# A change to a kernel

A Trainium2 kernel in raw Bass. Each change is traced through the code before it is run; then its result is given, and at the end why.

## The inputs

The reference program's inputs, by name, type and shape:

~~~text
x: float32 [8, 128, 128]
ctx_1024: float32 [8, 128, 128]
L0_attn_in_proj_w: float32 [512, 128]
L0_attn_conv_w: float32 [256, 1, 4]
L0_attn_conv_bias: float32 [256]
L0_attn_x_proj_w: float32 [40, 256]
L0_attn_dt_proj_w: float32 [256, 8]
L0_attn_dt_proj_bias: float32 [256]
L0_attn_A_log: float32 [256, 16]
L0_attn_D_skip: float32 [256]
L0_attn_convb_w: float32 [256, 1, 4]
L0_attn_convb_bias: float32 [256]
L0_attn_x_proj_b_w: float32 [40, 256]
L0_attn_dt_proj_b_w: float32 [256, 8]
L0_attn_dt_proj_b_bias: float32 [256]
L0_attn_A_b_log: float32 [256, 16]
L0_attn_D_b_skip: float32 [256]
L0_attn_out_proj_w: float32 [128, 256]
L0_xattn_Wq: float32 [128, 128]
L0_xattn_Wk: float32 [128, 128]
L0_xattn_Wv: float32 [128, 128]
L0_xattn_Wo: float32 [128, 128]
L0_ffn_gate_w: float32 [128, 8]
L0_ffn_w1: float32 [8, 128, 512]
L0_ffn_w2: float32 [8, 512, 128]
~~~

## The kernel

This version passes the check below. Parts that the changes do not touch are left out, as marked.

~~~python
from contextlib import ExitStack
import concourse.bass as bass
from concourse import mybir
F32 = mybir.dt.float32
BF16 = mybir.dt.bfloat16
U32 = mybir.dt.uint32
ALU = mybir.AluOpType
ACT = mybir.ActivationFunctionType
AX = mybir.AxisListType
P = 128
BANK = 512
EPS = 1e-5
def decoder_layer_kernel(nc, x, ctx_1024, in_proj_w, conv_w, conv_bias, x_proj_w, dt_proj_w, dt_proj_bias,
                         A_log, D_skip, convb_w, convb_bias, x_proj_b_w, dt_proj_b_w, dt_proj_b_bias,
                         A_b_log, D_b_skip, out_proj_w, Wq, Wk, Wv, Wo, gate_w, w1, w2, out):
    B, S, D = x.shape
    T = B * S
    TH = T // 2
    HB = B // 2
    DI = in_proj_w.shape[0] // 2
    NH = DI // P
    N = A_log.shape[1]
    R = dt_proj_w.shape[1]
    K = conv_w.shape[2]
    PAD = K - 1
    SP = S + 2 * PAD
    QUAD = 32
    B0, C0 = QUAD - N, 2 * QUAD - N
    XM = 3 * QUAD + R + 1
    VB = 2
    PAIRS = (B - VB) // 2
    RING = 4
    STEPS = 2 * N
    DA_BANKS, HT_BANK, Y_BANK = 3, 3, 5
    HEADS = 16
    DH = D // HEADS
    GH = 4
    CH = 8
    PARTS = {"A": (0, 2), "B": (2, 4), "C": (4, 8)}
    ROUTES = ((0, B // 2), (B // 2, B))
    E = gate_w.shape[1]
    F = w1.shape[2]
    FC = F // P
    CAP = 160
    EXTRA = CAP - P
    PER_B = P // EXTRA
    SLOTS = E * CAP
    ST = SLOTS // P
    ROW = D + 2
    SCALE = float(DH) ** -0.5
    assert S == P and D == P and TH == BANK and NH == 2 and CH * S == 2 * BANK
    d_slots = nc.dram_tensor("dispatched_tokens", (SLOTS, ROW), F32).ap()
    out_rows = out.rearrange("b s d -> (b s) d")
    d_b = nc.dram_tensor("b_rows", (2, N, T), F32).ap()
    with ExitStack() as ctx:
        def sb(name, shape, dt=F32):
            return ctx.enter_context(nc.sbuf_tensor(name, shape, dt))
        def sem(name):
            return ctx.enter_context(nc.semaphore(name))
        bank = ctx.enter_context(nc.psum_tensor("bank", [P, 8, BANK], F32))
# ... lines 61 to 95 left out
        arena = sb("arena", [P, 12, T])
        head_mask = sb("head_mask", [P, GH])
        k_maskT = sb("k_maskT", [P, B, GH, S])
        k_flat = k_maskT[:, :, :, :].rearrange("p b j k -> p (b j k)")
        v_pad = delta[:, :, :, :].rearrange("p a h t -> p (a h t)").rearrange("p (b h e) -> p b h e", b=B, h=HEADS)
        x1 = x_tok
        x2 = rows[:, :, :].rearrange("p a t -> p (a t)")[:, 0:B * ROW].rearrange("p (b d) -> p b d", d=ROW)
# ... lines 103 to 111 left out
        rmax = sb("rmax", [P, 2, CH])
        inv_sum = sb("inv_sum", [P, HEADS])
        route = sb("route", [P, 3, B, E])
        route_b = sb("route_b", [P, 8, B])
# ... lines 116 to 153 left out
        y_tile = arena[:, 6:8, :].rearrange("p a t -> p (a t)")[:, 0:ST * D].rearrange("p (j d) -> p j d", d=D)
        res3 = arena[:, 10:12, :].rearrange("p a t -> p (a t)")[:, 0:ST * D].rearrange("p (j d) -> p j d", d=D)
        y_alone = uT[:, 1, 0, :].rearrange("p (b d) -> p b d", b=B)
        mamba_in = [(conv_w, conv_bias, x_proj_w, dt_proj_w, dt_proj_bias, A_log, D_skip),
                    (convb_w, convb_bias, x_proj_b_w, dt_proj_b_w, dt_proj_b_bias, A_b_log, D_b_skip)]
        def col(vec, h):
            return vec_cols[:, NH * vec + h:NH * vec + h + 1]
        x_in, win_in, small_in, wout_in = sem("x_in"), sem("win_in"), sem("small_in"), sem("wout_in")
        conv_w_in, small_gp_in = sem("conv_w_in"), sem("small_gp_in")
        ctx_in, attn_w_in, moe_w_in = sem("ctx_in"), sem("attn_w_in"), sem("moe_w_in")
        full = [sem(f"bank{i}_full") for i in range(8)]
        read = [sem(f"bank{i}_read") for i in range(8)]
        dve, act, pool = sem("dve_steps"), sem("act_steps"), sem("pool_steps")
        ident_ok, consts_ok, dtw_ok, pads_ok = sem("ident_ok"), sem("consts_ok"), sem("dtw_ok"), sem("pads_ok")
        wk_ok, diag_ok, head_mask_ok = sem("wk_ok"), sem("diag_ok"), sem("head_mask_ok")
        b_rows_out, a_exp, a_ok = sem("b_rows_out"), sem("a_exp"), sem("a_ok")
        xpad_ok, conv_ok, silu_ok = sem("xproj_pad_ok"), sem("conv_ok"), sem("silu_ok")
        one_rows_ok, abs_ok, exp_abs_ok = sem("one_rows_ok"), sem("abs_ok"), sem("exp_abs_ok")
        rest_ok, log_ok, delta_ok = sem("rest_ok"), sem("log_ok"), sem("delta_ok")
        du_ok, edge_ok = sem("du_ok"), sem("edge_ok")
        b_in = [sem(f"b_row_in{k}") for k in range(RING)]
        dA_ok, dBx_ok, scanned = sem("dA_ok"), sem("dBx_ok"), sem("scanned")
        turned, acc_ok, part_ok, added = sem("turned"), sem("acc_ok"), sem("y_part_ok"), sem("added")
        var_ok, rstd_ok, x1_ok, x2_ok = sem("var_ok"), sem("rstd_ok"), sem("x1_ok"), sem("x2_ok")
        exp_ok = sem("exp_ok")
        av_half = sem("av_half")
        v_zero = sem("v_zero")
        masks_ok = sem("k_masks_ok")
        gate_d, gate_exp, route_mask = sem("gate_shifted"), sem("gate_exp"), sem("route_mask")
        slots_ok, zero_ok = sem("slots_ok"), sem("zero_ok")
        dispatched = [sem("first_batches_dispatched")] + [sem(f"batch{b}_dispatched") for b in range(B // 2, B)]
        LOADS = ((E, ST), (0, 1), (1, 2), (2, 4), (4, E))
        xe_in = [sem(f"xe_in{k}") for k in range(len(LOADS))]
        alone_ok, alone_out, stored = sem("alone_ok"), sem("alone_out"), sem("stored")
        token_ok, tile_var_ok = sem("token_ok"), sem("tile_var_ok")
        tile_std_ok, tile_ok = sem("tile_std_ok"), sem("tile_ok")
        centre_ok, std_ok = sem("centre_ok"), sem("std_ok")
        DONE = [j for e in range(E) for j in ((e, E + e // PER_B) if e % PER_B == PER_B - 1 else (e,))]
        plan = [("xT0", 0), ("xT1", 1), ("winT", 2), ("wkT0", 3), ("xi0", 5), ("xi1", 6), ("xproj", 7), ("dtw", 2)]
        plan += [("u0_0", 0), ("wkT1", 4), ("u0_1", 1), ("x0_0", 5), ("x0_1", 6), ("qkv", 3), ("woutT", 4)]
        plan += [(f"d0{h}{th}", 2 * h + th) for h in range(NH) for th in range(2)]
        plan += [("u1_0", 4), ("u1_1", 5), ("z00", 6), ("z01", 7), ("z10", 0), ("z11", 1)]
        plan += [("x1_0", 2), ("x1_1", 3), ("c0", 0), ("d100", 5), ("d101", 6), ("d110", 7), ("d111", 4), ("c1", 1), ("skip", 3)]
        plan += [("ctxT0", 5), ("ctxT1", 6), ("k0", 5), ("k1", 6)]
        scan_from = len(plan)
        plan += [(f"y{p}", Y_BANK + p) for p in range(PAIRS)]
        plan += [("yTA", 0), ("oA", 1), ("yTB", 2), ("oB", 1), ("x1TA", 0), ("v0", 5), ("qA", 2), ("centred", 6)]
        plan += [("s0", 0, 2), ("s1", 2, 2), ("yTC0", 7), ("yTC1", 6)]
        BETWEEN = {1: [("x1TB", 6), ("oC", 7), ("qB", 6)], 3: [("v1", 7)], 4: [("x1TC", 7)], 5: [("qC", 7)]}
        for i in range(2 * B):
            if 1 <= i < 2 * B - 1:
                plan += [(f"s{i + 1}", 2 * ((i + 1) % 2), 2)]
            plan += BETWEEN.get(i, [])
            if i % 2 == 1 and i >= 5:
                plan += [(f"avq{i // 2 - 2}", 7)]
            if i % 2 == 0 and i >= 6:
                plan += [(f"oT{i // 2 - 3}", 7)]
            if i >= 1:
                plan += [(f"pT{i - 1}", 4, 2)]
            if i % 2 == 0 and i >= 2:
                plan += [(f"av{i // 2 - 1}", 6)]
            if i % 2 == 0 and i >= 6:
                plan += [(f"wo{i // 2 - 3}", 7)]
        plan += [("raw0", 0), ("logits0", 1), (f"oT{B - 3}", 7), (f"pT{2 * B - 1}", 4, 2), (f"av{B - 1}", 6), ("count0", 2)]
        plan += [(f"avq{B - 2}", 3), (f"avq{B - 1}", 0), (f"wo{B - 3}", 7), (f"oT{B - 2}", 1), (f"oT{B - 1}", 2)]
        plan += [(f"wo{B - 2}", 3), (f"wo{B - 1}", 4), ("raw1", 5), ("raw2", 6), ("logits1", 1), ("count1", 2)]
        plan += [("xeX", 5), ("xeT0", 0), ("xeT1", 7)]
        for e in range(E + 2):
            plan += [(f"h{e}", 1 + 2 * (e % 2), 2)] if e < E else []
            plan += [(f"xeT{e + 2}", 0)] if e < E - 2 else []
            plan += [(f"eoT{e - 1}", 5)] if 1 <= e <= E else []
            plan += [(f"eo{DONE[n]}", 6 + n % 2) for n in range(len(DONE)) if DONE[n] == e - 2 or DONE[n] >= E and DONE[n - 1] == e - 2]
        where, before, holder, uses = {}, {}, [None] * 8, [0] * 8
        for n, (name, i, *width) in enumerate(plan):
            if n == scan_from:
                held_at_scan, holder = list(holder), [None] * Y_BANK + holder[Y_BANK:]
            banks = range(i, i + (width or [1])[0])
            where[name] = (i, uses[i])
            before[name] = sorted({holder[k] for k in banks} - {None})
            uses[i] += 1
            for k in banks:
                holder[k] = name
        def wait_read(eng, name):
            i, n = where[name]
            eng.wait_ge(read[i], n + 1)
        def to_fill(pe, name):
            for old in before[name]:
                wait_read(pe, old)
            return bank[:, where[name][0], :]
        def filled(name, last):
            last.then_inc(full[where[name][0]], 1)
        def to_read(eng, name):
            i, n = where[name]
            eng.wait_ge(full[i], n + 1)
            return bank[:, i, :]
        def was_read(name, last):
            last.then_inc(read[where[name][0]], 1)
        TILES = [(h, q) for q in range(2) for h in range(NH)]
        def half(th):
            return slice(TH * th, TH * th + TH)
        def group(g):
            return slice(HB * g, HB * g + HB)
        def tiles(ap, n):
            return ap.rearrange("p (a c) -> p a c", a=n)
        def hT(g, b):
            return bank[:, HT_BANK + (b // 2) % 2, DI * (b % 2):DI * (b % 2) + DI]
        def scans_of(g, h):
            return 4 * g + 2 + h + 1
        def pairs_of(g, b):
            return HB * g + b // 2 + 1
        def sums_of(g, b):
            return VB * g + b + 1
        def parts_of(g, b):
            return (B - VB) * g + b - VB + 1
        def adds_of(g, p):
            return PAIRS * g + p + 1
# ... lines 270 to 318 left out
            def link(ins):
                steps[0] += 1
                ins.then_inc(pool, 1)
                gp.wait_ge(pool, steps[0])
# ... lines 323 to 357 left out
            def add_log_1(h):
                for th in range(2):
                    wait_read(gp, f"d1{h}{th}")
                gp.wait_ge(log_ok, NH + h + 1)
                gp.tensor_tensor(delta[:, 1, h, :], delta[:, 1, h, :], soft[1][h][1], ALU.add).then_inc(delta_ok, 1)
            def weigh_u1(h):
                gp.wait_ge(delta_ok, NH + h + 1)
                gp.tensor_tensor(du[:, 1, h, :], delta[:, 1, h, :], uT[:, 1, h, :], ALU.mult).then_inc(du_ok, 1)
            def dbx_step(g, dr):
                gp.wait_ge(b_in[g % RING], 16 * (g // RING + 1))
                if g == 1:
                    for h in range(NH):
                        for th in range(2):
                            wait_read(gp, f"d1{h}{th}")
                for h in range(NH):
                    gp.wait_ge(du_ok, NH * dr + h + 1)
                    if g >= 2:
                        gp.wait_ge(scanned, scans_of(g - 2, h))
                    gp.tensor_tensor(dBx[g % 2][h], du[:, dr, h, :], b_bc[:, g % RING, :], ALU.mult).then_inc(dBx_ok, 1)
# ... lines 377 to 382 left out
            def rstd_of(norm, g, first, last):
                gp.wait_ge(var_ok, B * norm + last)
                link(gp.tensor_scalar(rstd[:, first:last], moments[:, first:last, 1], EPS, None, ALU.add))
                gp.tensor_tensor(rstd[:, first:last], rstd[:, first:last], neg_half[:, first:last],
                                 ALU.pow).then_inc(rstd_ok, 1)
# ... lines 388 to 415 left out
        def _(sc):
            def evacuate(name, dst, rearranged=lambda ap: ap, func=ACT.Copy, **how):
                was_read(name, sc.activation(dst, rearranged(to_read(sc, name)), func, **how))
# ... lines 419 to 429 left out
            def silu_first(dr, th):
                evacuate(f"u{dr}_{th}", uT[:, dr, 0, half(th)], func=ACT.Silu, bias=col(dr, 0))
            def silu_second(dr, th):
                sc.wait_ge(conv_ok, 2 * dr + th + 1)
                sc.activation(uT[:, dr, 1, half(th)], u_pre[:, dr, half(th)], ACT.Silu,
                              bias=col(dr, 1)).then_inc(silu_ok, 1)
            def copy_rows(dr, th):
                src = to_read(sc, f"x{dr}_{th}")
                sc.wait_ge(one_rows_ok, 1)
                last = sc.activation(rows[0:XM, dr, half(th)], src[0:XM, :], ACT.Identity, bias=one_rows[0:XM, :])
                was_read(f"x{dr}_{th}", last)
            def exp_abs(dr, h):
                e, _ = soft[dr][h]
                for th in range(2):
                    sc.activation(e[:, half(th)], to_read(sc, f"d{dr}{h}{th}"), ACT.Abs).then_inc(abs_ok, 1)
                sc.wait_ge(abs_ok, 2 * NH * dr + 2 * h + 2)
                sc.activation(e, e, ACT.Exp, scale=-1.0).then_inc(exp_abs_ok, 1)
            def log_one_plus(dr, h):
                e, _ = soft[dr][h]
                sc.wait_ge(exp_abs_ok, NH * dr + h + 1)
                sc.activation(delta[:, dr, h, :], e, ACT.Ln, bias=1.0).then_inc(log_ok, 1)
            def silu_z(q):
                h, th = q // 2, q % 2
                evacuate(f"z{h}{th}", szT[:, h, half(th)], func=ACT.Silu)
# ... lines 454 to 501 left out
            def weigh(g, b):
                dr, n, p = g // N, g % N, (b - VB) // 2
                sc.wait_ge(turned, pairs_of(g, b))
                if g >= 1:
                    sc.wait_ge(added, adds_of(g - 1, p))
                at = DI * (b % 2)
                sc.activation(y_part[:, p, at:at + DI], hT(g, b), ACT.Copy,
                              scale=c_col[:, dr, b, n:n + 1]).then_inc(part_ok, 1)
# ... lines 510 to 530 left out
            def mask_keys(g, j):
                sc.activation(k_maskT[:, group(g), j, :], tiles(kT[:, half(g)], HB), ACT.Copy,
                              scale=head_mask[:, j:j + 1]).then_inc(masks_ok, 1)
            def copy_v(g):
                evacuate(f"v{g}", v_pad[:, group(g), :, 0:DH].rearrange("p b h e -> p (b h) e"),
                         lambda ap: tiles(ap, HB * HEADS))
            def copy_part(kind, name, dst):
                first, last = PARTS[name]
                evacuate(f"{kind}{name}", dst[:, S * first:S * last], lambda ap: ap[:, 0:S * (last - first)])
            sc.wait_ge(dBx_ok, NH * STEPS)
            sc.wait_ge(head_mask_ok, 1)
            for g in range(2):
                wait_read(sc, f"k{g}")
            for j in range(GH):
                mask_keys(0, j)
            for b in (4, 5, 6, 7):
# ... lines 547 to 553 left out
            def route_exp(g):
                bs = slice(*ROUTES[g])
                sc.wait_ge(gate_d, g + 1)
                sc.activation(route[:, 1, bs, :], route[:, 0, bs, :], ACT.Exp).then_inc(gate_exp, 1)
            def copy_probs(c):
                to_read(sc, f"pT{c}")
                if c >= 2:
                    if c % 2:
                        to_read(sc, f"av{c // 2 - 1}")
                    else:
                        sc.wait_ge(av_half, c // 2)
                was_read(f"pT{c}", sc.activation(probT[c % 2].rearrange("p h k -> p (h k)"),
                                                 bank[:, 4:6, :].rearrange("p a t -> p (a t)"), ACT.Copy))
            def copy_values(b):
                if b >= 2:
                    to_read(sc, f"avq{b - 2}")
                evacuate(f"av{b}", avT[b % 2])
            def copy_out(b):
                if b >= 2:
                    to_read(sc, f"wo{b - 2}")
                evacuate(f"oT{b}", oT[b % 2], lambda ap: ap[:, 0:S])
            for i in range(2 * B):
# ... lines 576 to 587 left out
                if i < 2:
                    for j in (2 * i, 2 * i + 1):
                        mask_keys(1, j)
                if i % 2 == 1 and i >= 3:
                    copy_values(i // 2 - 1)
                if i == 3:
                    copy_v(1)
                if i % 2 == 1 and i >= 5:
                    copy_out(i // 2 - 2)
            copy_probs(2 * B - 1)
# ... lines 598 to 608 left out
            def root_of_tile(n):
                j = DONE[n]
                sc.wait_ge(tile_var_ok, n + 1)
                sc.activation(tile_std[:, j:j + 1], tile_moments[:, j, 1:2], ACT.Sqrt, bias=eps[:, :]).then_inc(tile_std_ok, 1)
            def copy_xe(e):
                evacuate(f"xeT{e}", xeT[:, e, 0:P], lambda ap: ap[:, 0:P])
            copy_xe(0)
            copy_xe(1)
            for e in range(E):
# ... lines 618 to 625 left out
                for n in range(len(DONE)):
                    if DONE[n] < E and DONE[n] == e - 2 or DONE[n] >= E and DONE[n - 1] == e - 2:
                        root_of_tile(n)
            for n in range(len(DONE)):
# ... lines 630 to 632 left out
        def _(pe):
            def turn(dst, src):
                return pe.transpose(dst, src, ident[0:src.shape[0], 0:src.shape[0]])
            def turn_group(name, sources):
                dst = to_fill(pe, name)
                for n, src in enumerate(sources):
                    last = turn(dst[0:src.shape[1], src.shape[0] * n:src.shape[0] * (n + 1)], src)
                filled(name, last)
            def keep_busy(k, times):
                for _ in range(times):
                    turn(bank[:, k, 0:P], ident[:, :])
# ... lines 644 to 650 left out
            def turn_taps(dr):
                pe.wait_ge(wk_ok, K * (dr + 1))
                turn_group(f"wkT{dr}", [wk[:, dr, k, :] for k in range(K)])
# ... lines 654 to 656 left out
            def project_in(name, c, th):
                dst = to_fill(pe, name)
                filled(name, pe.matmul(dst, winT[:, c, :], xT[:, group(th), PAD:PAD + S], start=True, stop=True))
            for th in range(2):
                wait_read(pe, f"xT{th}")
                project_in(f"xi{th}", 1, th)
            def conv(dr, th):
                wait_read(pe, f"wkT{dr}")
                dst = to_fill(pe, f"u{dr}_{th}")
                for k in range(K):
                    off = k if dr == 0 else 2 * PAD - k
                    last = pe.matmul(dst, wkT[:, dr, k, :], xT[:, group(th), off:off + S],
                                     start=(k == 0), stop=(k == K - 1))
                filled(f"u{dr}_{th}", last)
            pe.wait_ge(small_in, 16 * 6)
            dst = to_fill(pe, "xproj")
            RX = R + 2 * N
            for j in range(2 * NH):
                turn(dst[:, RX * j:RX * (j + 1)], xproj[:, j // NH, P * (j % NH):P * (j % NH) + P])
            filled("xproj", turn(dst[:, 256:256 + 4 * NH], vec_rows[:, :]))
            pe.wait_ge(dtw_ok, 1)
            turn_group("dtw", [dtw[:, j // NH, j % NH, :] for j in range(2 * NH)])
# ... lines 679 to 681 left out
            def project_rows(dr, th):
                wait_read(pe, f"u{dr}_{th}")
                pe.wait_ge(silu_ok, 2 * dr + th + 1)
                dst = to_fill(pe, f"x{dr}_{th}")
                for h in range(NH):
                    last = pe.matmul(dst[0:XM, :], xprojT[:, dr, h, :], uT[:, dr, h, half(th)],
                                     start=(h == 0), stop=(h == NH - 1))
                filled(f"x{dr}_{th}", last)
            def turn_c(dr):
                dst = to_fill(pe, f"c{dr}")
                for b in range(B):
                    last = pe.transpose(dst[:, QUAD * b:QUAD * b + QUAD], rows[QUAD:2 * QUAD, dr, S * b:S * b + S],
                                        ident[QUAD:2 * QUAD, QUAD:2 * QUAD])
                filled(f"c{dr}", last)
            def project_delta(dr, j):
                h, th = j // 2, j % 2
                dst = to_fill(pe, f"d{dr}{h}{th}")
                filled(f"d{dr}{h}{th}", pe.matmul(dst, dtT[QUAD * j:QUAD * j + R + 1, dr, h, :],
                                                  rows[QUAD * j:QUAD * j + R + 1, dr, half(th)], start=True, stop=True))
            def skip(dst, first, dr, fresh):
                for n in range(2 * NH):
                    b, h = first + n // NH, n % NH
                    last = pe.matmul(dst[:, P * n:P * n + P], uT[:, dr, h, S * b:S * b + S], diag_d[:, dr, h, :],
                                     start=(n == 0 and fresh), stop=False, skip_group_check=True)
                return last
            wait_read(pe, "xproj")
# ... lines 708 to 731 left out
            pe.wait_ge(diag_ok, 1)
            dst = to_fill(pe, "skip")
            skip(dst, 0, 0, True)
            filled("skip", skip(dst, 0, 1, False))
            def turn_pair(g, b):
                if g == 0 and b < 4:
                    wait_read(pe, held_at_scan[HT_BANK + b // 2])
                elif b < 4:
# ... lines 740 to 748 left out
            def add_part(g, p):
                if g == 0:
                    to_fill(pe, f"y{p}")
                pe.wait_ge(part_ok, parts_of(g, VB + 2 * p + 1))
                last = pe.matmul(bank[:, Y_BANK + p, :], ident[:, :], y_part[:, p, :], start=(g == 0), stop=False,
                                 skip_group_check=True)
                if g < STEPS - 1:
                    last.then_inc(added, 1)
                else:
                    filled(f"y{p}", last)
            pe.wait_ge(ctx_in, 16)
            for g in range(2):
                turn_group(f"ctxT{g}", [ctx_tok[:, b, :] for b in range(HB * g, HB * g + HB)])
            wait_read(pe, "qkv")
            for g in range(2):
                wait_read(pe, f"ctxT{g}")
                filled(f"k{g}", pe.matmul(to_fill(pe, f"k{g}"), qkvoT[:, 1, :], ctxT[:, half(g)], start=True, stop=True))
            wait_read(pe, "d110")
            keep_busy(where["d110"][0], 26)
            for g in range(STEPS):
# ... lines 769 to 779 left out
                for b in (4, 6):
                    turn_pair(g, b)
                if 2 <= g < 2 + 4 * PAIRS and g % 2 == 0:
                    at = g // 2 - 1
                    skip(bank[:, Y_BANK + at // 2, :], VB + 2 * (at // 2), at % 2, False)
                add_part(g, 0)
            def y_rows(b, h):
                if b < VB:
                    return acc[:, b, P * h:P * h + P]
                return y_sb[:, (b - VB) // 2, DI * (b % 2) + P * h:DI * (b % 2) + P * h + P]
            def project_y(name):
                first, last_b = PARTS[name]
                for turned_y in ([f"yT{name}"] if name != "C" else ["yTC0", "yTC1"]):
                    wait_read(pe, turned_y)
                dst = to_fill(pe, f"o{name}")
                for b in range(first, last_b):
                    for h in range(NH):
                        last = pe.matmul(dst[:, D * (b - first):D * (b - first) + D], yzT[:, h, S * b:S * b + S],
                                         woutT[:, h, :], start=(h == 0), stop=(h == NH - 1))
                filled(f"o{name}", last)
            def turn_x1(name):
                first, last_b = PARTS[name]
                pe.wait_ge(x1_ok, last_b)
                turn_group(f"x1T{name}", [x1[:, b, :] for b in range(first, last_b)])
            def queries(name):
                first, last_b = PARTS[name]
                wait_read(pe, f"x1T{name}")
                dst = to_fill(pe, f"q{name}")
                filled(f"q{name}", pe.matmul(dst[:, 0:S * (last_b - first)], qkvoT[:, 0, :], x1T[:, S * first:S * last_b],
                                             start=True, stop=True))
            def values(g, batches):
                dst = to_fill(pe, f"v{g}") if batches[0] == 0 else bank[:, where[f"v{g}"][0], :]
                for b in batches:
                    t0 = TH * g + S * b
                    last = pe.matmul(dst[:, D * b:D * b + D], ctxT[:, t0:t0 + S], qkvoT[:, 2, :],
                                     start=True, stop=True)
                if batches[-1] == HB - 1:
                    filled(f"v{g}", last)
            last_g = STEPS - 1
            add_part(last_g - 1, 1)
            for b in range(VB):
                pe.wait_ge(acc_ok, sums_of(last_g, b))
            turn_group("yTA", [y_rows(b, h) for h in range(NH) for b in range(*PARTS["A"])])
            add_part(last_g - 1, 2)
            add_part(last_g, 0)
            wait_read(pe, "woutT")
            pe.wait_ge(scanned, 4 * STEPS)
            project_y("A")
            for b in (4, 6):
                turn_pair(last_g, b)
            wait_read(pe, "y0")
            turn_group("yTB", [y_rows(b, h) for h in range(NH) for b in range(*PARTS["B"])])
            add_part(last_g, 1)
            project_y("B")
            turn_x1("A")
            values(0, (0, 1))
            queries("A")
            values(0, (2, 3))
            pe.wait_ge(centre_ok, 2)
            pe.wait_ge(moe_w_in, 48)
            filled("centred", pe.matmul(to_fill(pe, "centred")[:, 0:E], centre[:, :], gate[:, :], start=True, stop=True))
            def scores(i):
                b, c = i // 2, i % 2
                to_fill(pe, f"s{i}")
                pe.wait_ge(masks_ok, GH * (b // HB) + GH)
                wait_read(pe, f"q{'AABBCCCC'[b]}")
                for g in (2 * c, 2 * c + 1):
                    in_g = slice(GH * DH * g, GH * DH * g + GH * DH)
                    last = pe.matmul(bank[:, g, :], qT[in_g, S * b:S * b + S],
                                     k_maskT[in_g, b, :, :].rearrange("p j k -> p (j k)"), start=True, stop=True)
                filled(f"s{i}", last)
            def turn_probs(i):
                pe.wait_ge(exp_ok, i + 1)
                to_fill(pe, f"pT{i}")
                for h in range(CH):
                    last = turn(bank[:, 4 + h // 4, S * (h % 4):S * (h % 4) + S], prob[i % 3][:, h, :])
                filled(f"pT{i}", last)
            def weigh_values(i):
                b, c = i // 2, i % 2
                wait_read(pe, f"v{b // HB}")
                wait_read(pe, f"pT{i}")
                dst = bank[:, where[f"av{b}"][0], :] if c else to_fill(pe, f"av{b}")
                for h in range(CH * c, CH * c + CH):
                    g, j = h // GH, h % GH
                    last = pe.matmul(dst[32 * j:32 * j + 32, S * g:S * g + S], v_pad[:, b, h, :],
                                     probT[c][:, h % CH, :], start=True, stop=True)
                if not c:
                    last.then_inc(av_half, 1)
                else:
                    filled(f"av{b}", last)
            def turn_values(b):
                wait_read(pe, f"av{b}")
                dst = to_fill(pe, f"avq{b}")
                for g in range(HEADS // GH):
                    last = turn(dst[:, S * g:S * g + S], avT[b % 2][:, S * g:S * g + S])
                filled(f"avq{b}", last)
            def turn_out(b):
                wait_read(pe, f"avq{b}")
                dst = to_fill(pe, f"oT{b}")
                filled(f"oT{b}", turn(dst[:, 0:S], o_tok[b % 2]))
            def project_out(b):
                wait_read(pe, f"oT{b}")
                dst = to_fill(pe, f"wo{b}")
                filled(f"wo{b}", pe.matmul(dst[:, 0:D], oT[b % 2], qkvoT[:, 3, :], start=True, stop=True))
            def turn_residuals(name, first, last_b):
                dst = to_fill(pe, name)
                for b in range(first, last_b):
                    wait_read(pe, f"wo{b}")
                    last = turn(dst[:, S * (b - first):S * (b - first) + S], res2[:, b, :])
                filled(name, last)
            def gate_logits(g):
                first, last_b = ROUTES[g]
                dst = to_fill(pe, f"logits{g}")
                wait_read(pe, "centred")
                wait_read(pe, f"raw{g}")
                for b in range(first, last_b):
                    if b == B - 1:
                        wait_read(pe, "raw2")
                    last = pe.matmul(dst[:, E * (b - first):E * (b - first) + E], rawT[:, S * b:S * b + S], gate_c[:, :],
                                     start=True, stop=True)
                filled(f"logits{g}", last)
            def count_tokens(g):
                first, last_b = ROUTES[g]
                many = last_b - first
                pe.wait_ge(consts_ok, 5)
                pe.wait_ge(route_mask, g + 1)
                dst = to_fill(pe, f"count{g}")
                masks = route_mask_bf[:, :, :].rearrange("p b e -> p (b e)")
                pe.matmul(dst[:, 0:many * E], tri[:, :], masks[:, E * first:E * last_b], start=True, stop=False,
                          skip_group_check=True)
                for ago in range(1, last_b):
                    skipped = max(ago - first, 0)
                    last = pe.matmul(dst[:, E * skipped:E * many], ones[:, :],
                                     masks[:, E * (first + skipped - ago):E * (last_b - ago)],
                                     start=False, stop=(ago == last_b - 1), skip_group_check=True)
                filled(f"count{g}", last)
            pe.wait_ge(v_zero, 2)
            scores(0)
            add_part(last_g, 2)
            scores(1)
            for k in (1, 2):
                wait_read(pe, f"y{k}")
            for h in range(NH):
                turn_group(f"yTC{h}", [y_rows(b, h) for b in range(*PARTS["C"])])
            for i in range(2 * B):
                if 1 <= i < 2 * B - 1:
                    scores(i + 1)
                if i == 5:
                    queries("C")
                if i % 2 == 0 and i >= 6:
                    turn_out(i // 2 - 3)
                if i >= 1:
                    turn_probs(i - 1)
                if i == 1:
                    turn_x1("B")
                    project_y("C")
                    queries("B")
                if i == 4:
                    turn_x1("C")
                if i == 2 * B - 1:
                    turn_residuals("raw0", *ROUTES[0])
                if i % 2 == 1 and i >= 5:
                    turn_values(i // 2 - 2)
                if i >= 2:
                    weigh_values(i - 2)
                if i == 3:
                    values(1, range(HB))
                if i % 2 == 0 and i >= 6:
                    project_out(i // 2 - 3)
            gate_logits(0)
            turn_out(B - 3)
            turn_probs(2 * B - 1)
            weigh_values(2 * B - 2)
            count_tokens(0)
            weigh_values(2 * B - 1)
            turn_values(B - 2)
            turn_values(B - 1)
            project_out(B - 3)
            turn_out(B - 2)
            turn_out(B - 1)
            project_out(B - 2)
            project_out(B - 1)
            turn_residuals("raw1", HB, B - 1)
            turn_residuals("raw2", B - 1, B)
            gate_logits(1)
            count_tokens(1)
            wait_read(pe, f"wo{B - 3}")
            idle_bank = where[f"wo{B - 3}"][0]
            keep_busy(idle_bank, 16)
            pe.wait_ge(slots_ok, 4)
            keep_busy(idle_bank, 16)
            for k in range(1, HB + 1):
                pe.wait_ge(dispatched[k], 16)
                keep_busy(idle_bank, 11)
            keep_busy(idle_bank, 5)
            def turn_xe(e):
                pe.wait_ge(xe_in[[k for k, (first, last) in enumerate(LOADS) if first <= e < last][0]], 16)
                dst = to_fill(pe, f"xeT{e}")
                filled(f"xeT{e}", turn(dst[:, 0:P], xe[:, e, 0:D]))
            pe.wait_ge(xe_in[0], 16)
            dst = to_fill(pe, "xeX")
            for k in range(ST - E):
                last = turn(dst[:, P * k:P * k + P], xe[:, E + k, 0:D])
            filled("xeX", last)
            turn_xe(0)
            turn_xe(1)
            wait_read(pe, "xeX")
            def first_product(e):
                wait_read(pe, f"xeT{e}")
                to_fill(pe, f"h{e}")
                for c in range(FC):
                    at = (BANK // 2) * (c % 2)
                    last = pe.matmul(bank[:, where[f"h{e}"][0] + c // 2, at:at + CAP],
                                     w1_sb[:, e, P * c:P * c + P], xeT[:, e, :], start=True, stop=True)
                filled(f"h{e}", last)
            def second_product(e, chunks):
                wait_read(pe, f"h{e}")
                dst = bank[:, where[f"eoT{e}"][0], :] if chunks[0] else to_fill(pe, f"eoT{e}")
                for c in chunks:
                    last = pe.matmul(dst[:, 0:CAP], w2_sb[:, e, c, :], hid[e % 2][:, c, :],
                                     start=(c == 0), stop=(c == FC - 1))
                if chunks[-1] == FC - 1:
                    filled(f"eoT{e}", last)
            def turn_back(e):
                wait_read(pe, f"eoT{e}")
                dst = to_fill(pe, f"eo{e}")
                filled(f"eo{e}", turn(dst[:, 0:D], eoT[:, e, :]))
                if e % PER_B == PER_B - 1:
                    k = E + e // PER_B
                    dst = to_fill(pe, f"eo{k}")
                    filled(f"eo{k}", turn(dst[:, 0:D], extraT[:, e // PER_B, :]))
            for e in range(E):
                first_product(e)
# ... lines 1013 to 1023 left out
        def _(ve):
            steps = [0]
            def link(ins):
                steps[0] += 1
                ins.then_inc(dve, 1)
                ve.wait_ge(dve, steps[0])
            def evacuate(name, dst, rearranged=lambda ap: ap):
                was_read(name, ve.tensor_copy(dst, rearranged(to_read(ve, name))))
# ... lines 1032 to 1063 left out
            ve.tensor_reduce(one_rows[:, :], ident[:, :].rearrange("p (g r) -> p g r", r=QUAD)[:, :, R:R + 1],
                             AX.XY, ALU.add).then_inc(one_rows_ok, 1)
            ve.tensor_reduce(head_mask[:, :], ident[:, :].rearrange("p (g j i) -> p j g i", g=4, j=GH),
                             AX.XY, ALU.add).then_inc(head_mask_ok, 1)
            ve.wait_ge(head_mask_ok, 1)
# ... lines 1069 to 1072 left out
            def clear_edge(k, dr):
                edge = (S - 1) * dr
                ve.memset(tiles(bank[:, k, :], HB)[:, :, edge:edge + 1], 0.0).then_inc(edge_ok, 1)
            def add_rest(dr, h):
                e, rest = soft[dr][h]
                ve.wait_ge(exp_abs_ok, NH * dr + h + 1)
                link(ve.tensor_scalar(rest, e, 1.0, -1.0, ALU.add, ALU.add))
                ve.tensor_tensor(rest, e, rest, ALU.subtract).then_inc(rest_ok, 1)
                ve.wait_ge(rest_ok, NH * dr + h + 1)
                for th in range(2):
                    ve.wait_ge(abs_ok, 2 * NH * dr + 2 * h + th + 1)
                    src = to_read(ve, f"d{dr}{h}{th}")
                    was_read(f"d{dr}{h}{th}", ve.scalar_tensor_tensor(rest[:, half(th)], src, 0.0, rest[:, half(th)],
                                                                      ALU.max, ALU.add))
            def add_log(h):
                _, rest = soft[0][h]
                for th in range(2):
                    wait_read(ve, f"d0{h}{th}")
                ve.wait_ge(log_ok, h + 1)
                ve.tensor_tensor(delta[:, 0, h, :], delta[:, 0, h, :], rest, ALU.add).then_inc(delta_ok, 1)
            def weigh_u(h):
                ve.wait_ge(delta_ok, h + 1)
                ve.wait_ge(silu_ok, 2)
                ve.tensor_tensor(du[:, 0, h, :], delta[:, 0, h, :], uT[:, 0, h, :], ALU.mult).then_inc(du_ok, 1)
            def scan(k):
                g, (h, q) = k // 4, TILES[k % 4]
                dr = g // N
                ve.wait_ge(dA_ok, k + 1)
                ve.wait_ge(dBx_ok, NH * g + h + 1)
                if g >= 2:
                    ve.wait_ge(turned, pairs_of(g - 2, HB * q + HB - 1))
                o, a, v = hs[g % 2][h][:, half(q)], bank[:, k % DA_BANKS, :], dBx[g % 2][h][:, half(q)]
                if dr:
                    o, a, v = o[:, ::-1], a[:, ::-1], v[:, ::-1]
                ve.tensor_tensor_scan(o, a, v, 0.0, ALU.mult, ALU.add).then_inc(scanned, 1)
            def sum_y(g, b):
                dr, n = g // N, g % N
                ve.wait_ge(turned, pairs_of(g, b))
                if g == 0:
                    wait_read(ve, "skip")
                else:
                    ve.wait_ge(acc_ok, sums_of(g - 1, b))
                ve.scalar_tensor_tensor(acc[:, b, :], hT(g, b), c_col[:, dr, b, n:n + 1], acc[:, b, :],
                                        ALU.mult, ALU.add).then_inc(acc_ok, 1)
# ... lines 1117 to 1139 left out
                    scan(k)
                    if 4 * N - DA_BANKS <= k < 4 * N:
                        ve.wait_ge(scanned, k + 1)
                        clear_edge(k % DA_BANKS, 1)
            def gate_y(name, h, kind):
                first, last = PARTS[name]
                t0, t1, wide = S * first, S * last, S * (last - first)
                for th in range(2):
                    wait_read(ve, f"z{h}{th}")
                src = to_read(ve, kind)
                at = wide * h if kind[-1] == name else 0
                return ve.tensor_tensor(yzT[:, h, t0:t1], src[:, at:at + wide], szT[:, h, t0:t1], ALU.mult)
            def moments_of(res, b):
                link(ve.bn_stats(stats[:, b, :], res[:, b, 0:D]))
                ve.bn_aggr(moments[:, b, :], stats[:, b, :]).then_inc(var_ok, 1)
            def normalize(res, dst, norm, g, first, last, done):
                if norm < 2:
                    ve.wait_ge(rstd_ok, 3 * norm + g + 1)
                for b in range(first, last):
                    ve.tensor_scalar(dst[:, b, 0:D], res[:, b, 0:D], moments[:, b, 0:1], rstd[:, b:b + 1],
                                     ALU.subtract, ALU.mult).then_inc(done, 1)
            def add_x(name):
                first, last = PARTS[name]
                src = tiles(to_read(ve, f"o{name}")[:, 0:D * (last - first)], last - first)
                was_read(f"o{name}", ve.tensor_tensor(res1[:, first:last, :], src, x_tok[:, first:last, :], ALU.add))
                wait_read(ve, f"o{name}")
                for b in range(first, last):
                    moments_of(res1, b)
            gate_y("A", 0, "yTA")
            was_read("yTA", gate_y("A", 1, "yTA"))
            evacuate("y0", y_sb[:, 0, :])
            add_x("A")
            gate_y("B", 0, "yTB")
            was_read("yTB", gate_y("B", 1, "yTB"))
            normalize(res1, x1, 0, 0, *PARTS["A"], x1_ok)
            add_x("B")
            def add_residual(b):
                src = to_read(ve, f"wo{b}")
                was_read(f"wo{b}", ve.tensor_tensor(res2[:, b, :], src[:, 0:D], x1[:, b, :], ALU.add))
            def shift_scores(i):
                c = i % 2
                to_read(ve, f"s{i}")
                src = bank[:, 2 * c:2 * c + 2, :].rearrange("p a (j k) -> p (a j) k", j=GH)
                if i >= 3:
                    to_read(ve, f"pT{i - 3}")
                if i >= 2:
                    wait_read(ve, f"s{i - 2}")
                steps[0] += 1
                ve.tensor_reduce(rmax[:, c, :], src, AX.X, ALU.max).then_inc(dve, 1)
                max_done = steps[0]
                if i % 2 == 1 and i >= 7:
                    add_residual(i // 2 - 3)
                ve.wait_ge(dve, max_done)
                was_read(f"s{i}", ve.tensor_tensor(prob[i % 3], src, rmax[:, c, :].unsqueeze(2).to_broadcast([P, CH, S]),
                                                   ALU.subtract))
            def normalize_values(b):
                by_head = to_read(ve, f"avq{b}").rearrange("p (h e) -> p h e", h=HEADS)
                if b:
                    wait_read(ve, f"avq{b - 1}")
                link(ve.reciprocal(inv_sum[:, :], by_head[:, :, DH]))
                if b >= 2:
                    to_read(ve, f"oT{b - 2}")
                was_read(f"avq{b}", ve.tensor_tensor(o_tok[b % 2].rearrange("p (h e) -> p h e", h=HEADS),
                                                     by_head[:, :, 0:DH],
                                                     inv_sum[:, :].unsqueeze(2).to_broadcast([P, HEADS, DH]), ALU.mult))
            def over_e(ap, many):
                return ap.unsqueeze(2).to_broadcast([P, many, E])
            def choose_expert(g):
                bs = slice(*ROUTES[g])
                many = bs.stop - bs.start
                top, chosen = (route_b[:, k, bs] for k in (0, 1))
                shifted, scratch = route[:, 0, bs, :], route[:, 2, bs, :]
                logits = tiles(to_read(ve, f"logits{g}")[:, 0:many * E], many)
                link(ve.tensor_reduce(top, logits, AX.X, ALU.max))
                steps[0] += 1
                ve.tensor_tensor(scratch, logits, over_e(top, many), ALU.is_ge).then_inc(dve, 1)
                at_top = steps[0]
                was_read(f"logits{g}", ve.tensor_tensor(shifted, logits, over_e(top, many), ALU.subtract))
                ve.wait_ge(dve, at_top)
                link(ve.tensor_tensor(scratch, scratch, rev_e[:, bs, :], ALU.mult))
                link(ve.tensor_reduce(chosen, scratch, AX.X, ALU.max))
                ve.tensor_tensor(route_mask_bf[:, bs, :], rev_e[:, bs, :], over_e(chosen, many),
                                 ALU.is_equal).then_inc(route_mask, 1)
                wait_read(ve, f"logits{g}")
                ve.wait_ge(rstd_ok, 3 + g + 1)
                ve.tensor_tensor(shifted, shifted, over_e(rstd[:, bs], many), ALU.mult).then_inc(gate_d, 1)
            def place_tokens(g):
                bs = slice(*ROUTES[g])
                many = bs.stop - bs.start
                chosen, total, shift, place, over, slot = (route_b[:, k, bs] for k in range(1, 7))
                e_exp, scratch = route[:, 1, bs, :], route[:, 2, bs, :]
                link(ve.tensor_scalar(shift, chosen, float(EXTRA - P), float(P - EXTRA * E), ALU.mult, ALU.add))
                counts = tiles(to_read(ve, f"count{g}")[:, 0:many * E], many)
                ve.wait_ge(route_mask, g + 1)
                was_read(f"count{g}", ve.tensor_tensor(scratch, counts, route_mask_bf[:, bs, :], ALU.mult))
                wait_read(ve, f"count{g}")
                link(ve.tensor_reduce(place, scratch, AX.X, ALU.add))
                ve.scalar_tensor_tensor(slot, chosen, -float(EXTRA), place, ALU.mult, ALU.add)
                ve.tensor_scalar(over, place, float(CAP), float(4 * SLOTS), ALU.is_gt, ALU.mult)
                link(ve.scalar_tensor_tensor(shift, place, float(P), shift, ALU.is_le, ALU.mult))
                ve.wait_ge(gate_exp, g + 1)
                link(ve.tensor_reduce(total, e_exp, AX.X, ALU.add))
                link(ve.scalar_tensor_tensor(slot, slot, float(SLOTS - P - 1), shift, ALU.add, ALU.add))
                ve.tensor_tensor(slot_u[:, bs], slot, over, ALU.add).then_inc(slots_ok, 1)
                ve.reciprocal(x2[:, bs, D], total).then_inc(slots_ok, 1)
            def end_batch(b):
                wait_read(ve, f"wo{b}")
                moments_of(res2, b)
            for i in range(2 * B):
                shift_scores(i)
                if i == 0:
                    normalize(res1, x1, 0, 1, *PARTS["B"], x1_ok)
                    for h in range(NH):
                        was_read(f"yTC{h}", gate_y("C", h, f"yTC{h}"))
                if i == 2:
                    add_x("C")
                if i == 3:
                    normalize(res1, x1, 0, 2, *PARTS["C"], x1_ok)
                if i == 2 * B - 1:
                    evacuate("raw0", rawT[:, half(0)])
                if i % 2 == 1 and i >= 5:
                    normalize_values(i // 2 - 2)
                if i % 2 == 0 and i >= 8:
                    end_batch(i // 2 - 4)
            end_batch(B - 4)
            normalize(res2, x2, 1, 0, *ROUTES[0], x2_ok)
            choose_expert(0)
            place_tokens(0)
            normalize_values(B - 2)
            normalize_values(B - 1)
            add_residual(B - 3)
            end_batch(B - 3)
            add_residual(B - 2)
            add_residual(B - 1)
            end_batch(B - 2)
            end_batch(B - 1)
            choose_expert(1)
            place_tokens(1)
            normalize(res2, x2, 1, 1, *ROUTES[1], x2_ok)
            for b in range(B):
                moments_of(x2, b)
            ve.wait_ge(std_ok, 1)
            link(ve.reciprocal(rstd[:, :], std[:, :]))
            normalize(x2, y_alone, 2, 0, 0, B, alone_ok)
            def finish_tile(j):
                src = to_read(ve, f"eo{j}")
                for k in range(len(LOADS)):
                    ve.wait_ge(xe_in[k], 16)
                was_read(f"eo{j}", ve.scalar_tensor_tensor(res3[:, j, :], src[:, 0:D], xe[:, j, D:D + 1], xe[:, j, 0:D],
                                                           ALU.mult, ALU.add))
                wait_read(ve, f"eo{j}")
                link(ve.bn_stats(tile_stats[:, j, :], res3[:, j, :]))
                ve.bn_aggr(tile_moments[:, j, :], tile_stats[:, j, :]).then_inc(tile_var_ok, 1)
            def store_tile(j):
                ve.wait_ge(tile_std_ok, DONE.index(j) + 1)
                link(ve.reciprocal(tile_rstd[:, j:j + 1], tile_std[:, j:j + 1]))
                ve.tensor_scalar(y_tile[:, j, :], res3[:, j, :], tile_moments[:, j, 0:1], tile_rstd[:, j:j + 1],
                                 ALU.subtract, ALU.mult).then_inc(tile_ok, 1)
            evacuate("xeX", xeT[:, :, P:CAP], lambda ap: ap[:, 0:P * (ST - E)].rearrange("p (e s) -> p e s", e=E))
            for e in range(E):
                src = to_read(ve, f"eoT{e}")
                ve.tensor_copy(eoT[:, e, :], src[:, 0:P])
                at = EXTRA * (e % PER_B)
                was_read(f"eoT{e}", ve.tensor_copy(extraT[:, e // PER_B, at:at + EXTRA], src[:, P:CAP]))
                if e >= 2:
                    store_tile(e - 2)
                    if (e - 1) % PER_B == 0:
                        store_tile(E + (e - 2) // PER_B)
                if e >= 1:
                    finish_tile(e - 1)
                    if e % PER_B == 0:
                        finish_tile(E + (e - 1) // PER_B)
            finish_tile(E - 1)
            store_tile(E - 2)
            finish_tile(ST - 1)
            store_tile(E - 1)
            store_tile(ST - 1)
_INS = ["x", "ctx_1024", "L0_attn_in_proj_w", "L0_attn_conv_w", "L0_attn_conv_bias", "L0_attn_x_proj_w",
# ... lines 1318 to 1321 left out
def kernel(**inputs):
# ... lines 1323 to 1328 left out
    for name in _INS:
        a = _np.ascontiguousarray(inputs[name])
        arrays[f"in_{name}"] = a
        args.append(nc.dram_tensor(f"in_{name}", a.shape, _mybir.dt.from_np(a.dtype), kind="ExternalInput").ap())
    shape = inputs["x"].shape
    args.append(nc.dram_tensor("out_0", shape, _mybir.dt.from_np(_np.dtype("float32")), kind="ExternalOutput").ap())
# ... lines 1335 to 1338 left out
~~~

## The check

Each version is built for the chip and then run in the instruction-level simulator with its race detector on. The run must end, and the outputs must be finite and agree with the reference within bounds. A version can fail by a data race, a semaphore race, a deadlock, NaN or inf, wrong values, a read of memory that it has not written, or a refusal by the build. The simulator fills memory that was never written with NaN and refuses most reads of bytes that still belong to an earlier tile. The race detector takes semaphore waits and drains, with what follows from them, as order. Queue order serves between TensorE's matmuls and transposes, except in the row-tile case below; on another engine it does not order a compute instruction's write after an earlier compute instruction's read, whatever the distance. It also counts as data races, when nothing orders them, two engines on one PSUM bank and 32-partition quadrant, reads included; two matmuls from different row tiles of one tiling mode into one bank and quadrant; and two Pool instructions in which different Q7 cores both read or both write the same 16 partitions, the cores being counted from each operand's start partition. A wait on an engine's compute instruction covers its earlier compute instructions. Most reads of SBUF or PSUM bytes last written under another tensor's name are refused, padding included.

## Change 1, to the kernel above

~~~diff
--- before.py
+++ after.py
@@ -201,8 +201,8 @@
         plan += [("s0", 0, 2), ("s1", 2, 2), ("yTC0", 7), ("yTC1", 6)]
         BETWEEN = {1: [("x1TB", 6), ("oC", 7), ("qB", 6)], 3: [("v1", 7)], 4: [("x1TC", 7)], 5: [("qC", 7)]}
         for i in range(2 * B):
-            if 1 <= i < 2 * B - 1:
-                plan += [(f"s{i + 1}", 2 * ((i + 1) % 2), 2)]
+            if i % 2 == 1 and i < 2 * B - 1:
+                plan += [(f"s{i + 1}", 0, 2), (f"s{i + 2}", 2, 2)]
             plan += BETWEEN.get(i, [])
             if i % 2 == 1 and i >= 5:
                 plan += [(f"avq{i // 2 - 2}", 7)]
@@ -838,16 +838,17 @@
             pe.wait_ge(centre_ok, 2)
             pe.wait_ge(moe_w_in, 48)
             filled("centred", pe.matmul(to_fill(pe, "centred")[:, 0:E], centre[:, :], gate[:, :], start=True, stop=True))
-            def scores(i):
-                b, c = i // 2, i % 2
-                to_fill(pe, f"s{i}")
+            def scores(b):
+                for c in range(2):
+                    to_fill(pe, f"s{2 * b + c}")
                 pe.wait_ge(masks_ok, GH * (b // HB) + GH)
                 wait_read(pe, f"q{'AABBCCCC'[b]}")
-                for g in (2 * c, 2 * c + 1):
+                for g in range(HEADS // GH):
                     in_g = slice(GH * DH * g, GH * DH * g + GH * DH)
                     last = pe.matmul(bank[:, g, :], qT[in_g, S * b:S * b + S],
                                      k_maskT[in_g, b, :, :].rearrange("p j k -> p (j k)"), start=True, stop=True)
-                filled(f"s{i}", last)
+                    if g % 2:
+                        filled(f"s{2 * b + g // 2}", last)
             def turn_probs(i):
                 pe.wait_ge(exp_ok, i + 1)
                 to_fill(pe, f"pT{i}")
@@ -916,20 +917,19 @@
             pe.wait_ge(v_zero, 2)
             scores(0)
             add_part(last_g, 2)
-            scores(1)
             for k in (1, 2):
                 wait_read(pe, f"y{k}")
             for h in range(NH):
                 turn_group(f"yTC{h}", [y_rows(b, h) for b in range(*PARTS["C"])])
             for i in range(2 * B):
-                if 1 <= i < 2 * B - 1:
-                    scores(i + 1)
                 if i == 5:
                     queries("C")
                 if i % 2 == 0 and i >= 6:
                     turn_out(i // 2 - 3)
                 if i >= 1:
                     turn_probs(i - 1)
+                if i % 2 == 1 and i < 2 * B - 1:
+                    scores(i // 2 + 1)
                 if i == 1:
                     turn_x1("B")
                     project_y("C")
@@ -1187,8 +1187,6 @@
                 steps[0] += 1
                 ve.tensor_reduce(rmax[:, c, :], src, AX.X, ALU.max).then_inc(dve, 1)
                 max_done = steps[0]
-                if i % 2 == 1 and i >= 7:
-                    add_residual(i // 2 - 3)
                 ve.wait_ge(dve, max_done)
                 was_read(f"s{i}", ve.tensor_tensor(prob[i % 3], src, rmax[:, c, :].unsqueeze(2).to_broadcast([P, CH, S]),
                                                    ALU.subtract))
@@ -1257,11 +1255,11 @@
                     normalize(res1, x1, 0, 2, *PARTS["C"], x1_ok)
                 if i == 2 * B - 1:
                     evacuate("raw0", rawT[:, half(0)])
+                if i % 2 == 1 and i >= 7:
+                    add_residual(i // 2 - 3)
+                    end_batch(i // 2 - 3)
                 if i % 2 == 1 and i >= 5:
                     normalize_values(i // 2 - 2)
-                if i % 2 == 0 and i >= 8:
-                    end_batch(i // 2 - 4)
-            end_batch(B - 4)
             normalize(res2, x2, 1, 0, *ROUTES[0], x2_ok)
             choose_expert(0)
             place_tokens(0)
~~~

### Trace

1. The diff in order.
 - Plan: odd i below 15 now books s{i+1} on banks 0-1 and s{i+2} on banks 2-3. Before, each i from 1 to 14 booked one name.
 - scores(b) now fills both halves of batch b: four matmuls into banks 0..3, full[0] after g=1 and full[2] after g=3.
 - Before the loop, scores(1) goes; scores(0) now also fills s1, ahead of add_part(last_g, 2).
 - In the PE loop, scores(i//2+1) runs on odd i below 15, after turn_probs(i-1) instead of before it.
 - shift_scores loses add_residual.
 - The DVE loop gains add_residual and end_batch on odd i>=7, after evacuate("raw0") and before normalize_values. The even-i end_batch and end_batch(B-4) go. These touch bank 7, res2, stats, moments and var_ok.

2. Names and counts, with B=8. Odd i = 1, 3, ..., 13 book s2/s3, s4/s5, ..., s14/s15. With s0 and s1 that is all 16, each once. PE calls scores(0), then scores(1) at i=1, scores(2) at i=3, up to scores(7) at i=13. Even names stay in order on full[0]/read[0] and odd names on full[2]/read[2]. Banks 0-3 have no BETWEEN user, so raw0, logits0 and count0 still find s14, s14 and s15 as holders, and avq6 (bank 3) finds s15. The plan has s before pT while PE issues pT first, but pT sits on banks 4-5, so no per-bank order is inverted.

3. Does s1 now reach bank 3 too early? The holders of banks 0-4 are reset to None at scan_from, so to_fill for s1 waits only for qA on bank 2. Bank 3 also holds hT pairs: hT uses HT_BANK + (b//2)%2, so b=4,5 is the last pair there and b=6,7 is in bank 4. The readers of b=4,5 are weigh(last_g, 4) and (last_g, 5) on ScalarE. add_part(last_g, 1) waits `parts_of(g, VB + 2 * p + 1)`, which is the part of b=5, and PE runs it before project_y("B"), hence before scores(0). The remaining add_part(last_g, 2) concerns b=6,7 in bank 4. The dA banks 0-2 are covered by `pe.wait_ge(scanned, 4 * STEPS)`. Bank 3 is free for s1.

4. Matmul legality and completion. Each g uses the 32 rows in_g and its own bank g, so two row tiles of one call never share a bank, and the earlier contents were read under to_fill's waits, or, for bank 3 before s1, under the part_ok wait of step 3. full[0] rises on the g=1 matmul; the Trainium skill's TensorE page says matmuls complete in program order, so g=0 is covered. full[2] rises on g=3 likewise. start=True on each bank clears only that bank's bits.

5. Bank conflicts between PE and DVE. While DVE reads s{2b} in banks 0-1, PE may write s{2b+1} in banks 2-3: different banks. scores(b) first waits for the reads of both s{2b-2} and s{2b-1}, signalled by the final subtract of each shift_scores. That subtract follows the reduce, which is waited through dve. No overlap.

6. Can the paired wait deadlock? At i=1, PE does turn_probs(0), which needs exp 0 and so shift_scores(0). Then scores(1) needs shift_scores(1). DVE reaches that after gate_y("C"), whose yTC0/yTC1 PE issued before the loop, and s1 is already filled. At i=7, scores(4) needs shift_scores(7): s7 came from scores(3) at i=5, and its to_read of pT4 is met by turn_probs(4) at i=5. At i=13, scores(7) needs shift_scores(13): s13 is from i=11 and pT10 from i=11. In DVE's preceding odd iteration, i=11, add_residual(2) needs wo2 (PE i=10) and normalize_values(3) needs avq3 (PE i=11, after scores(6)). Scores(6) in turn waits only for shift_scores(11), which DVE passes first. No cycle.

7. turn_probs before scores. turn_probs(i-1) needs exp_ok i and the read of pT{i-2} by copy_probs. For i=7, copy_probs(5) waits av1, completed by weigh_values(3) at PE i=5. None of this depends on s{i+1}. The exp lines (576 to 587) are left out; the printed producers they can draw on keep their PE positions, except s, and odd s is only earlier.

8. Operands of the earlier odd half. scores(b) needs q for 'AABBCCCC'[b]: b=2 at i=3 uses qB from i=1, b=4 at i=7 uses qC from i=5. masks_ok 8 is needed for b=4, and mask_keys(1, j) is issued in ScalarE's i=0 and 1. The ScalarE copies that write qT and k_maskT for batch b write the rows of both halves, so the same waits cover the earlier half.

9. prob and rmax. Could an early s{i} let DVE overwrite prob[i%3]? shift_scores still does to_read of pT{i-3} before the subtract, after PE's transpose of that buffer. rmax[:, c] is guarded by wait_read of s{i-2}. With add_residual removed, ve.wait_ge(dve, max_done) still stands between reduce and subtract, and no other dve increment falls between them.

10. Moved residual and bank 7. At DVE i=7: shift_scores(7), add_residual(0), end_batch(0), normalize_values(1). wo0 was filled at PE i=6. turn_values(1) at PE i=7 waits for its read, after scores(4), which needs only shift_scores(7). So avq1 follows, and read[7] rises in plan order: wo0, avq1, oT1. The wait_read of wo0 in end_batch counts only increments already forced to come before.

11. Last trip, i=15, the tightest. DVE does shift_scores(15), then evacuate("raw0"), and only then add_residual(4). Does raw0 depend on wo4? turn_residuals("raw0", 0, 4) waits for wo0..wo3; wo3 is read at DVE i=13. Its bank 0 waits for s14, read at DVE i=14. PE issues it before turn_values(5), which is the one waiting for wo4. PE fills raw0, DVE copies it and reads wo4, then PE turns avq5. No circle.

12. Statistics. Odd i = 7, 9, 11, 13, 15 gives end_batch 0..4, the same set and order as before. end_batch opens with wait_read(wo b), which orders bn_stats after the DVE write of res2; the VectorE page of the Trainium skill warns that the pipeline flush alone does not, and this wait supplies it. bn_stats to bn_aggr is linked. moments[0] is overwritten at i=7; its norm-0 reads were at or before i=3, with dve waits on later instructions between. rstd_of for norm 1 waits var_ok 12, now reached at i=13 after all norm-0 normalizes. normalize(res2, ..., 1, 0) waits rstd_ok 4 and so has its moments. Values are unchanged.

13. Weighing: the riskiest new access is s1's write of bank 3 ahead of add_part(last_g, 2), closed by the part_ok wait in add_part(last_g, 1). The riskiest order is raw0 before wo4, closed by PE issuing turn_residuals before turn_values(5). Left-out ScalarE lines leave a small doubt. The forecast is that the version passes.

Verdict before the run: it passes the check (chance of passing: 92 in 100).

### Result

The version passed the check.

## Why change 1 passed

A near version deadlocked:

~~~text
DeadlockException: Deadlock detected!
simulate(): machine quiescent with 17 timeline(s) still parked — deadlock:
  Core 0: PE waits for ACT, ACT waits for PE.
  Core 0: PE is stuck at I-3242 (Matmult, kernel.py:635): bank7_read (Sem124) is 11 and must be >= 12. ACT I-1676 (Activation, kernel.py:418) would add 1, but comes 1 instruction after I-1674, where ACT is stuck; 21 more instructions would add to it.
  Core 0: ACT is stuck at I-1674 (Activation, kernel.py:418): bank6_full (Sem115) is 13 and must be >= 14. PE I-3255 (Matmult, kernel.py:865) 
~~~

From that version to this one:

~~~diff
--- before.py
+++ after.py
@@ -1256,9 +1256,9 @@
                 if i == 2 * B - 1:
                     evacuate("raw0", rawT[:, half(0)])
-                if i % 2 == 1 and i >= 5:
-                    normalize_values(i // 2 - 2)
                 if i % 2 == 1 and i >= 7:
                     add_residual(i // 2 - 3)
                     end_batch(i // 2 - 3)
+                if i % 2 == 1 and i >= 5:
+                    normalize_values(i // 2 - 2)
             normalize(res2, x2, 1, 0, *ROUTES[0], x2_ok)
             choose_expert(0)
~~~

The place most easily broken is bank 7, where `wo0`, `avq1`, `oT1` follow one another in the plan. `avq1` has `wo0` as prior holder, so PE's turn_values(1) at i=7 waits for the read of `wo0`. That read is add_residual(0), which change 1 moves out of `shift_scores` to DVE's i=7. It stays ahead of normalize_values(1), which waits for `avq1`. That order of the two `if` blocks keeps it right.

The near version puts `normalize_values(i // 2 - 2)` first: DVE waits for `avq1`, PE for the read of `wo0`. Counting the plan's uses of bank 7, `wo0` is the twelfth, so its wait is bank7_read >= 12, and the message shows 11. PE is stuck in a transpose, likely turn_values(1).

The message names ACT as the other party, but only as an engine that could add to the counter. ACT's wait, bank6_full >= 14, is for the fourteenth use of bank 6, `av2`, filled by weigh_values(5) behind the stuck transpose. The ACT increment just after it is likely copy_out(1), the read of `oT1`. The DVE half of the cycle comes from the code; the message does not print it. The deciding rule, that a bank's refill waits for its old holder's read, is `to_fill` in the code.

On a chip. No chip run of this version is shown, and a pass in the simulator leaves that open.

The trace in hindsight. The forecast was right. Step 10 decided it: it sets add_residual(0) before normalize_values(1) and has turn_values(1) wait for the read of `wo0`. Step 11 does the same for i=15 with `wo4` and `avq5`. Step 13 names as riskiest order "raw0 before wo4"; the near run broke on the order of step 10, which that step had already closed. Steps 7 and 12 rest partly on left-out ScalarE lines and left-out calls of `rstd_of`; the pass settles those doubts for the simulator.

To carry over. When the read that frees a PSUM bank is moved within an engine's queue, check that it still precedes every wait of that engine for the bank's next tenant, since PE fills that tenant only after the read.
